# A change to a kernel

A Trainium2 kernel in raw Bass. Each change is traced through the code before it is run; then its result is given, and at the end why.

## The inputs

From the reference program:

~~~python
kernel_name = 'mk_gnn_ffn_d1_gnn_r8_ab3d14'
~~~

The reference program's inputs, by name, type and shape:

~~~text
x: float32 [12500, 256]
src: int32 [212500]
dst: int32 [212500]
L0_gnn_W: float32 [256, 256]
L0_gnn_att_src: float32 [4, 64]
L0_gnn_att_dst: float32 [4, 64]
L0_gnn_bias: float32 [256]
L0_gnn_ln_gamma: float32 [256]
L0_gnn_ln_beta: float32 [256]
L0_ffn_Wr: float32 [256, 8]
L0_ffn_br: float32 [8]
L0_ffn_W1: float32 [8, 256, 512]
L0_ffn_b1: float32 [8, 512]
L0_ffn_W2: float32 [8, 512, 256]
L0_ffn_b2: float32 [8, 256]
L0_ffn_gamma: float32 [256]
L0_ffn_beta: float32 [256]
~~~

## The kernel

This version passes the check below. Parts that the changes do not touch are left out, as marked.

~~~python
from contextlib import ExitStack
import math
import concourse.bass as bass
from concourse import mybir
F32 = mybir.dt.float32
BF16 = mybir.dt.bfloat16
I16 = mybir.dt.int16
I32 = mybir.dt.int32
U32 = mybir.dt.uint32
ALU = mybir.AluOpType
ACT = mybir.ActivationFunctionType
X = mybir.AxisListType.X
P = 128
TILES = 14
# ... lines 15 to 20 stand in the diff
PAIR_RING = 4
TOP16 = (1 << 15) - 1
NEG_SLOPE, LN_EPS, DEN_EPS = 0.2, 1e-5, 1e-16
# ... lines 24 to 27 left out
def sizes(N, E):
    chunks = -(-E // CHUNK)
# ... lines 30 to 34 left out
class At:
    def __init__(self, k, mul, off):
        self.k, self.mul, self.off = k, mul, off
    def number(self, lead=0):
        return self.k * self.mul + (self.off + lead)
    def slot(self, lead=0, ring=None):
        return (self.off + lead) % (ring or self.mul)
    def landed(self, dmas, lead=0, ring=None):
        ring = ring or self.mul
        return self.k * (16 * dmas * (self.mul // ring)) + 16 * dmas * ((self.off + lead) // ring + 1)
class Ticks:
    def __init__(self, sem, names, back):
        self.sem, self.names, self.back, self.at = sem, names.split(), back, 0
        assert len(set(self.names)) == len(self.names)
    def mark(self, name, ins):
        assert self.names[self.at % len(self.names)] == name, (name, self.names[self.at % len(self.names)])
        self.at += 1
        ins.then_inc(self.sem, 1)
    def value(self, name, at, lead=0):
        n = len(self.names)
        return at.k * (n * at.mul) + ((at.off + lead + self.back) * n + self.names.index(name) + 1)
    def wait(self, eng, name, at, lead=0):
        eng.wait_ge(self.sem, self.value(name, at, lead))
    def skip(self, eng, names, at):
        i = self.names.index(names[0])
        assert self.names[i:i + len(names)] == list(names) and self.at % len(self.names) == i
        eng.wait_ge(self.sem, self.value(names[0], at) - 1)
        eng.sem_inc(self.sem, len(names))
        self.at += len(names)
    def credit(self, eng, ahead=(), rounds=0):
        full = self.back - (rounds or bool(ahead))
        self.at = self.names.index(ahead[0]) if ahead else 0
        eng.sem_inc(self.sem, len(self.names) * full + self.at)
    def rest(self, eng, ahead, then=None):
        n, a = self.names.index(then[0]) if then else len(self.names), self.at
        assert self.names[a - len(ahead):a] == list(ahead)
        if a < n:
            eng.wait_ge(self.sem, len(self.names) * (self.back - 1) + a)
            eng.sem_inc(self.sem, n - a)
        self.at = n if then else 0
def build(nc, x, src_t, dst, W, att_src, att_dst, g_bias, g_gamma, g_beta, Wr, br, W1, b1, W2, b2,
          f_gamma, f_beta, out, N, E):
    D = x.shape[1]
    H, C = att_src.shape
    NE, _, F = W1.shape
    KD, KF = D // P, F // P
    chunks, STEPS, BLOCKS, GROUPS = sizes(N, E)
    HC1 = H * (C + 1)
    ONE, AS, AD = HC1, HC1 + 1, HC1 + 1 + H
    TW = AD + H
    R5 = 1 + H
    SR = R5 * TILES
    SHIFT, HAS = HC1, HC1 + H
    AW = HAS + 1
    SCHED = 256
# ... lines 90 to 99 left out
    with ExitStack() as ctx:
        def sb(name, shape, dt=F32):
            return ctx.enter_context(nc.sbuf_tensor(name, shape, dt))
        def sem(name):
            return ctx.enter_context(nc.semaphore(name))
# ... lines 105 to 110 stand in the diff
        iota_col = sb("iota_col", [P, 1])
        ones = sb("ones", [P, P])
        eps = sb("eps", [P, 1])
# ... lines 114 to 116 left out
        wx = sb("wx", [P, KD, D + 2 * H])
# ... lines 118 to 120 left out
        y1 = sb("y1", [P, PAIR_RING, 2, 2])
# ... lines 122 to 129 left out
        step_tab = sb("step_tab", [1, 2, SCHED], I32)
# ... lines 131 to 133 left out
        turn = sb("turn", [1, 3])
        idx = [sb(f"idx{i}", [P, TILES], I32) for i in range(RING)]
        dst_s = sb("dst_s", [SR, 2, P], I16)
# ... lines 137 to 142 stand in the diff
        oh_b = sb("oh_b", [P, TILES, P], BF16)
        ohT = sb("ohT", [P, 2, TILES, P + 2], BF16)
        wcur = sb("wcur", [P, 2, 2])
        node = sb("node", [P, 2])
        sel = sb("sel", [P, RING])
        mask = sb("mask", [P, RING])
        newseg = sb("newseg", [SR, 2, P + 1])
        pen = sb("pen", [SR, 2, P])
        asrc = sb("asrc", [P, SR])
# ... lines 152 to 166 left out
        we = sb("we", [P, TILES, H])
        acc = sb("acc", [P, AW])
        carry = sb("carry", [1, AW])
        r_t = sb("r_t", [1, 1])
        r_m = sb("r_m", [1, 2, H])
        r_d = sb("r_d", [1, 2 * H])
# ... lines 173 to 181 left out
        ln2 = sb("ln2", [P, 4])
# ... lines 183 to 196 left out
        ft = sb("ft", [P, QB])
        fv = sb("fv", [P, QB])
        fh = sb("fh", [P, QB])
# ... lines 200 to 205 stand in the diff
            return flat[:, at:at + math.prod(shape)].rearrange(
                f"p ({' '.join(names)}) -> p {' '.join(names)}", **dict(zip(names, shape)))
        n_in, n_row, n_xT = PAIR_RING * 2 * D, PAIR_RING * 2 * TW, 4 * KD * P
        x_in = part(flat_msg, 0, PAIR_RING, 2, D)
        row_out = part(flat_msg, n_in, PAIR_RING, 2, TW)
        xT = part(flat_msg, n_in + n_row, 2, 2, KD, P)
        w_att = part(flat_msg, n_in + n_row + n_xT, KD, 2, D)
        hT = part(flat_msg, 0, 2 * KF, GROUP)
        fxn = part(flat_msg, 2 * TILES * HC1 - 2 * QB * D, 2, QB, D)
        assert 2 * TILES * HC1 - 2 * QB * D >= max(TILES * HC1, 2 * KF * GROUP)
# ... lines 216 to 221 stand in the diff
        w2_sb = part(flat_rows, slot_size + n_w, 2, KF, D)
        fo = part(flat_rows, slot_size + 2 * n_w, 2, QB, D)
        fxT = part(flat_rows, 3 * slot_size, 2, KD, GROUP)
# ... lines 225 to 234 left out
        s_dst16 = sem("s_dst16")
        s_first_idx = sem("s_first_idx")
        s_idx = [sem(f"s_idx{i}") for i in range(RING)]
# ... lines 238 to 243 stand in the diff
        s_fb1 = sem("s_fb1")
        s_fw2 = sem("s_fw2")
        s_fx = [sem(f"s_fx{i}") for i in range(3)]
        s_stored = sem("s_stored")
        s_const = sem("s_const")
        s_pool = sem("s_pool")
# ... lines 250 to 252 left out
        s_nested = sem("s_nested")
        s_granted = sem("s_granted")
        s_dve_held = sem("s_dve_held")
        s_sp_held = sem("s_sp_held")
        s_turn = sem("s_turn")
        p1_pe = Ticks(sem("p1_pe"), "T* R0 R1", 4)
        p1_dve = Ticks(sem("p1_dve"), "xT* stats* mv*", 4)
        p1_act = Ticks(sem("p1_act"), "row0 lg0 row1 lg1 ln* rstd*", 4)
# ... lines 261 to 272 stand in the diff
        ROOT = "v vh seed sq0 t0 r0 sq1 t1 r1 sq2 t2 rstd".split()
        DVE3_A = ["st", "mv"] + ROOT + ["xn", "xT"]
        ROOT2 = [n + "'" for n in ROOT]
        HID = [f"h{i}" for i in range(2 * KF)]
        dve3 = Ticks(sem("dve3"), " ".join(DVE3_A) + " res b2 st2 mv2 " + " ".join(ROOT2) + " gam normed out", 2)
        act3 = Ticks(sem("act3"), " ".join(HID), 2)
        pe3 = Ticks(sem("pe3"), " ".join(HID) + " half xT out", 2)
        sp3 = Ticks(sem("sp3"), "stored", 3)
# ... lines 281 to 283 left out
        psS = bank[5]
        psT, psR, psM = bank[0][0:SR, 0:P], bank[0][:, P:P + SR], bank[0][:, P + SR:P + 4 * SR]
        psO = [bank[i][:, :].bitcast(BF16)[:, 0:TILES // 2 * P] for i in (1, 2)]
# ... lines 287 to 292 stand in the diff
        psY = [bank[i][:, :].rearrange("p (q d) -> p q d", d=D) for i in (6, 7)]
        N_ATT = 3
# ... lines 295 to 307 left out
        def head_cols(ap):
            return ap.rearrange("p (h c) -> p h c", h=H)
        def over(ap, n):
            return ap.unsqueeze(len(ap.shape)).to_broadcast([*ap.shape, n])
# ... lines 312 to 332 stand in the diff
        @block.sync
        def _(sp):
            sp.dma_start(wx[:, :, 0:D], W.rearrange("(k p) n -> p k n", p=P)).then_inc(s_w, 16)
# ... lines 336 to 351 left out
            sp.dma_start(wide, dst[0:P * EP].rearrange("(p e) -> p e", p=P)).then_inc(s_wide, 16)
# ... lines 353 to 367 left out
            def load_edges(at):
                slot = at.slot(1)
                c = sp.value_load(step_tab[0:1, 1, bass.ds(at.number(5), 1)], min_val=0, max_val=chunks - 1)
                sp.dma_start(idx[slot][:, :], src_t[bass.ds(c * P, P), :]).then_inc(s_idx[slot], 16)
            def load_dst(slot, c):
                sp.dma_start(dst_s[:, slot, :], dst16.rearrange("(t o e) -> t o e", o=1, e=P)
                             [bass.ds(c * TILES, TILES), :, :].to_broadcast([TILES, R5, P])).then_inc(s_dst[slot], 16)
                sp.dma_start(dst_b[:, slot, :], dst16.rearrange("(a e) -> a e", e=CHUNK)
                             [bass.ds(c, 1), :].to_broadcast([P, CHUNK])).then_inc(s_dst[slot], 16)
            def load_window(at, lead):
                slot = at.slot(lead)
# ... lines 379 to 388 stand in the diff
                    dve2.wait(sp, "ohT^", at)
                    hold(sp, s_sp_held)
                    load_dst(at.slot(0, 2), sp.value_load(step_tab[0:1, 1, bass.ds(at.number(4), 1)],
                                                          min_val=0, max_val=chunks - 1))
                if prev and at.off > 1:
                    sp.wait_ge(s_mid, at.k * (16 * RING) + 16 * (at.off - 1))
                    hold(sp, s_sp_held)
                sp2.skip(sp, ["stored"], at)
                if prev:
                    dve2.wait(sp, "xmid", at)
                    hold(sp, s_sp_held)
                    w = sp.value_load(step_tab[0:1, 0, bass.ds(at.number(-1), 1)], min_val=0, max_val=N)
# ... lines 401 to 407 stand in the diff
            sp.dma_start(dst16[0:P * EP].rearrange("(p e) -> p e", p=P), narrow).then_inc(s_dst16, 16)
            pairs(SCHED_AT[1], PAIRS // PAIR_RING * PAIR_RING)
            for at in each_pair(PAIRS // PAIR_RING * PAIR_RING, PAIRS):
                pair(at, False)
            total = steps_to_run(sp)
# ... lines 413 to 417 left out
                sp.wait_ge(s_tab[j], 16 * (len(range(j, PAIRS, PAIR_RING)) + 1))
                sp.wait_ge(s_x[j], 16 * len(range(j, LOADED, PAIR_RING)))
# ... lines 420 to 425 stand in the diff
                sp.dma_start(fx[:, at.slot(lead), :, :],
                             x_mid[bass.ds(at.number(lead) * GROUP, GROUP), :].rearrange("(q p) d -> p q d", p=P))\
                  .then_inc(s_fx[at.slot(lead)], 16)
            dve2.wait(sp, MSGS[-1], last, -2)
            hold(sp, s_sp_held)
            act2.wait(sp, "msgs", last, -2)
# ... lines 432 to 436 left out
            for slot in range(RING):
                for sem_, n in ((s_idx, (total + (RING + RING - 1 - slot)) // RING * 16),
                                (s_win, (total + (2 + RING - 1 - slot)) // RING * 32)):
                    sp.wait_ge(sem_[slot], n)
# ... lines 441 to 446 stand in the diff
            for i, e in enumerate(picked):
                sp.dma_start(w1_sb[:, i, :, :],
                             W1[bass.ds(e, 1), :, :].rearrange("o (k p) f -> p (o k) f", p=P)).then_inc(s_fw1[i], 16)
                sp.dma_start(b1_sb[:, i, :], b1[bass.ds(e, 1), :].rearrange("o (k p) -> p (o k)", p=P),
                             allow_slow_non_contiguous=True).then_inc(s_fb1, 16)
            for i, e in enumerate(picked):
                sp.dma_start(w2_sb[:, i, :, :],
                             W2[bass.ds(e, 1), :, :].rearrange("o (k p) f -> p (o k) f", p=P)).then_inc(s_fw2, 16)
                sp.dma_start(b2_sb[:, i, :], b2[bass.ds(e, 1), :].to_broadcast([P, D])).then_inc(s_fw2, 16)
            sp.wait_ge(s_mid, total * 16)
# ... lines 457 to 481 left out
        def _(pool):
# ... lines 483 to 485 left out
            pool.memset(eps[:, :], LN_EPS).then_inc(s_const, 1)
            pool.memset(zeros[:, :], 0.0).then_inc(s_const, 1)
            pool.memset(ident[:, :], 0.0).then_inc(s_const, 1)
# ... lines 489 to 491 left out
            pool.memset(row_out[:, :, :, :], 1.0).then_inc(s_pool, 1)
            pool.memset(newseg[:, :, :], 1.0).then_inc(s_pool, 1)
            pool.memset(acc[:, :], 1.0).then_inc(s_pool, 1)
            pool.memset(carry[:, :], 0.0).then_inc(s_pool, 1)
# ... lines 496 to 517 stand in the diff
                hold(pool, s_granted)
                dve2.wait(pool, MSGS[-1], at, -3)
                hold(pool, s_granted)
                if at.off > -1:
                    pool.wait_ge(s_turn, at.k * (2 * RING) + 2 * (at.off + 1))
# ... lines 523 to 529 stand in the diff
                    pool.indirect_dma_start(rows[:, slot, t, :], None, table,
                                            bass.IndirectOffsetOnAxis(ap=idx[slot][:, t:t + 1], axis=0),
                                            bounds_check=None, oob_is_err=False).then_inc(s_rows[slot], 16)
            walk(pool, total, gather)
            last = behind(total)[0]
            act2.wait(pool, "msgs", last, -3)
# ... lines 536 to 542 stand in the diff
            pe.wait_ge(s_const, 6)
            pe.wait_ge(s_w, 16)
            for k in range(KD):
                pe.matmul(psW[:, 0:D], ones[:, :], wx[:, k, 0:D], start=(k == 0), stop=(k == KD - 1))
            p1_pe.credit(pe, ahead=["T*"])
            def transpose_pair(at, lead):
                pe.wait_ge(s_x[at.slot(lead)], at.landed(1, lead))
                p1_dve.wait(pe, "xT*", at, lead - 3)
                for b in range(2):
                    for k in range(KD):
                        mm = pe.transpose(psX[(at.off + lead) % 2][:, b, k, :],
# ... lines 554 to 558 left out
            for k in range(KD):
                mm = pe.matmul(psW[:, D:], ones[:, :], wx[:, k, D:], start=(k == 0), stop=(k == KD - 1))
            mm.then_inc(s_once, 1)
            pe.wait_ge(s_setup, N_WX)
            def pair(at, more):
# ... lines 564 to 567 left out
                p1_dve.wait(pe, "xT*", at, -1)
                for b in range(2):
                    p1_act.wait(pe, ("lg0", "lg1")[b], at, -2)
                    for k in range(KD):
                        mm = pe.matmul(psH[at.off % 2 * 2 + b], xT[:, at.off % 2, b, k, :], wx[:, k, :],
# ... lines 573 to 584 left out
            for i in range(2):
                for half in range(2):
                    mm = pe.matmul(psS[:, i * SCHED + half * P:i * SCHED + (half + 1) * P], ones[:, :], s_diag[:, i, half, :],
                                   start=True, stop=True)
            mm.then_inc(s_once, 1)
            pairs(SCHED_AT[1], PAIRS // PAIR_RING * PAIR_RING)
            for at in each_pair(PAIRS // PAIR_RING * PAIR_RING, PAIRS):
                pair(at, at.number() < PAIRS - 1)
            p1_act.wait(pe, "lg1", each_pair(PAIRS - 1, PAIRS)[0])
# ... lines 594 to 604 stand in the diff
                            act2.wait(pe, "msgs0", at, lead)
                        elif t == TILES - ACT_TILES // 2:
                            act2.wait(pe, "msgs", at, lead)
                        elif t % 2 == 0 and t // 2 < len(MSGS):
                            dve2.wait(pe, MSGS[t // 2], at, lead)
                        mm = pe.matmul(psA, oh[:, of, t, :], msg[:, of, t, :], start=(t == 0), stop=(t == TILES - 1))
                    pe2.mark(name, mm)
                if ahead:
                    dve2.wait(pe, "LAST_LO*", at)
                    act2.wait(pe, "oh_b*", at)
                    for t in range(TILES):
                        mm = pe.matmul(psM[:, t * 3 * R5:(t + 1) * 3 * R5], oh_b[:, t, :],
# ... lines 617 to 620 left out
                if prev:
                    sums(range(EARLY, TILES), q, -1, "agg")
                else:
                    pe2.skip(pe, ["agg"], at)
# ... lines 625 to 630 stand in the diff
                    act2.wait(pe, "oh*", at)
                    for t in range(TILES):
                        ps, c = psO[2 * t // TILES], t % (TILES // 2) * P
# ... lines 634 to 640 stand in the diff
                        mm = pe.matmul(psE[:, t * 6 * H:(t + 1) * 6 * H], ohT[:, q, t, 0:P],
                                       adsh_p[:, :, :].rearrange("p a r -> p (a r)"), start=True, stop=True)
                    pe2.mark("expand*", mm)
                else:
                    pe2.skip(pe, ["expand*"], at)
                if own:
                    act2.wait(pe, "acc", at)
# ... lines 648 to 650 left out
                if prev:
                    act2.wait(pe, "lhs", at)
                    dve2.wait(pe, "mv_m", at, -1)
                    pe2.mark("router", pe.matmul(psZ, m_lhs[:, s:s + 1], x_o[:, s, 0:D + 1], start=False, stop=False,
# ... lines 655 to 660 stand in the diff
            walk(pe, total, step)
            last, over_last = behind(total)
            step(last, -2, 0)
            step(over_last, -2, -1)
            pe3.credit(pe, ahead=["xT"])
            def transpose_rows(at, lead):
                dve3.wait(pe, "xn", at, lead - 1)
                dve3.wait(pe, "xT", at, lead - 2)
                for k in range(KD):
                    for q in range(QB):
                        mm = pe.transpose(psF[k][:, q * P:(q + 1) * P],
                                          fxn[:, at.slot(lead), q, k * P:(k + 1) * P], ident[:, :])
                pe3.mark("xT", mm)
            def group(at):
                dve3.wait(pe, "xT", at, -1)
                for f in range(2 * KF):
# ... lines 677 to 682 left out
                    for k in range(KD):
                        mm = pe.matmul(u, w1_sb[:, e, k, fk * P:(fk + 1) * P], fxT[:, at.slot(), k, :],
# ... lines 685 to 688 left out
                for q in range(QB):
# ... lines 690 to 692 left out
                    for f in range(2 * KF):
# ... lines 694 to 696 left out
                        mm = pe.matmul(psY[q // 2][:, q % 2, :], hT[:, f, q * P:(q + 1) * P], w2_sb[:, e, fk, :],
                                       start=(f == 0), stop=(f == 2 * KF - 1))
                pe3.mark("out", mm)
            def last_group(at):
                n = QL * P
                dve3.wait(pe, "xT", at, -1)
                for f in range(2 * KF):
# ... lines 704 to 706 left out
                    for k in range(KD):
                        mm = pe.matmul(psU[f % len(psU)][:, 0:n], w1_sb[:, e, k, fk * P:(fk + 1) * P],
# ... lines 709 to 712 left out
                for q in range(QL):
                    for f in range(2 * KF):
# ... lines 715 to 717 left out
                        mm = pe.matmul(psY[q // 2][:, q % 2, :], hT[:, f, q * P:(q + 1) * P], w2_sb[:, e, fk, :],
# ... lines 719 to 722 left out
            fin_act.wait(pe, "lhs", fin)
# ... lines 724 to 726 left out
            for k in range(KD):
                mm = pe.matmul(bank[3][:, k:k + 1], zrow[0:1, k * P:(k + 1) * P], ones[0:1, 0:1], start=True, stop=True)
            mm.then_inc(s_once, 1)
            pe.wait_ge(s_setup, N_MEAN + 1)
            pe.wait_ge(s_fwr, 64)
            for k in range(KD):
                mm = pe.matmul(bank[4][0:1, 0:NE], zcol[:, k:k + 1], wr_sb[:, k, :], start=(k == 0), stop=(k == KD - 1))
            mm.then_inc(s_once, 1)
            pe.wait_ge(s_setup, N_TOP)
            pe.matmul(bank[5][:, 0:2], ones[0:1, :], rt[0:1, WTOP, 0:2], start=True, stop=True).then_inc(s_once, 1)
            pe.wait_ge(s_setup, N_TOP + 1)
            with pe.Fori(0, (GROUPS - 1) // 2) as k:
                for j in range(2):
                    group(At(k, 2, j))
            last_group(At(0, 2, GROUPS - 1))
        @block.scalar
# ... lines 743 to 754 stand in the diff
                p1_act.mark("ln*", act.activation(y1[:, s, :, 0], mv1[:, s, :, 1], ACT.Ln, bias=eps[:, 0:1]))
                p1_act.wait(act, "ln*", at, lead - 1)
                p1_act.mark("rstd*", act.activation(y1[:, s, :, 1], y1[:, s, :, 0], ACT.Exp, scale=-0.5))
# ... lines 758 to 773 left out
            with act.Fori(0, PAIRS // PAIR_RING) as k:
                for j in range(PAIR_RING):
# ... lines 776 to 786 stand in the diff
                        ins = act.activation(to[:, i * half:(i + 1) * half, :],
                                             psO[i].rearrange("p (t n) -> p t n", n=P), ACT.Copy)
                    return ins
                def messages(tiles, name):
                    for t in tiles:
                        for h in range(H):
                            ins = act.activation(head_cols(msg[:, s, t, :])[:, h, :],
                                                 head_cols(rows[:, at.slot(), t, 0:HC1])[:, h, :], ACT.Copy,
                                                 scale=we[:, t, h:h + 1])
                    act2.mark(name, ins)
                middle = TILES - ACT_TILES // 2
                if ahead:
                    pe2.wait(act, "turned^", at, -1)
                    pe2.wait(act, "nodemax*", at, -1)
# ... lines 801 to 803 left out
                if own:
                    dve2.wait(act, "DMIN", at)
# ... lines 806 to 809 left out
                if before:
                    pe2.wait(act, "carry", at, -1)
# ... lines 812 to 814 left out
                if own:
                    act2.wait(act, "we_act", at)
                    messages(range(TILES - ACT_TILES, middle), "msgs0")
# ... lines 818 to 824 stand in the diff
                else:
                    act2.skip(act, ["asrc^"], at)
                if own:
# ... lines 828 to 830 left out
                if prev:
                    dve2.wait(act, "r_d", at)
                    act2.mark("rexp", act.activation(r_f[:, :], r_d[:, :], ACT.Exp))
                    pe2.wait(act, "agg", at)
                    dve2.wait(act, "num3", at, -1)
                    pe2.wait(act, "carry", at, -1)
                    act2.mark("acc", act.activation(acc[:, 0:HC1], psA, ACT.Copy))
                    act2.wait(act, "rexp", at)
                    act2.wait(act, "carry", at)
                    for h in range(H):
                        ins = act.activation(head_cols(r_c[:, :])[:, h, :], head_cols(carry[:, 0:HC1])[:, h, :],
                                             ACT.Copy, scale=r_f[:, h:h + 1])
                    act2.mark("carried", ins)
                else:
                    act2.skip(act, ["rexp", "acc", "carried"], at)
                if ahead:
                    pe2.wait(act, "agg", at)
# ... lines 848 to 853 stand in the diff
                    dve2.wait(act, "mv_m", at, -1)
                    act2.mark("ln2", act.activation(ln2[:, 2:3], x_o[:, s, D + 1:D + 2], ACT.Ln, bias=eps[:, 0:1]))
                    act2.wait(act, "ln2", at)
                    act2.mark("y2", act.activation(ln2[:, 3:4], ln2[:, 2:3], ACT.Exp, scale=-0.5))
                    act2.wait(act, "y2", at)
                    pe2.wait(act, "router", at, -1)
                    act2.mark("lhs", act.activation(m_lhs[:, s:s + 1], mask[:, at.slot(-2):at.slot(-2) + 1], ACT.Copy,
                                                    scale=ln2[:, 3:4]))
                    dve2.wait(act, "mv", at)
                    act2.mark("ln1", act.activation(ln2[:, 0:1], mv2[:, 1:2], ACT.Ln, bias=eps[:, 0:1]))
                    act2.wait(act, "ln1", at)
# ... lines 865 to 871 left out
            dve2.wait(act, "mv_m", over_last)
            fin_act.mark("ln2", act.activation(ln2[:, 2:3], x_o[:, 0, D + 1:D + 2], ACT.Ln, bias=eps[:, 0:1]))
            fin_act.wait(act, "ln2", fin)
            fin_act.mark("y2", act.activation(ln2[:, 3:4], ln2[:, 2:3], ACT.Exp, scale=-0.5))
            fin_act.wait(act, "y2", fin)
            pe2.wait(act, "router", over_last)
            fin_act.mark("lhs", act.activation(m_lhs[:, 0:1], mask[:, 2:3], ACT.Copy, scale=ln2[:, 3:4]))
            for n in N_EXP:
                act.wait_ge(s_setup, n)
                act.activation(rt[:, 13, :], rt[:, 14, :], ACT.Exp).then_inc(s_exp, 1)
            act3.credit(act)
            def group(at, n):
                for f in range(2 * KF):
# ... lines 885 to 888 left out
                    act3.mark(HID[f], act.activation(hT[:, f, 0:n], psU[f % len(psU)][:, 0:n], ACT.Gelu,
                                                     bias=b1_sb[:, e, fk:fk + 1]))
# ... lines 891 to 896 left out
        def _(dve):
# ... lines 898 to 902 left out
            def prepare(at, lead):
# ... lines 904 to 908 left out
                for b in range(2):
                    ins = dve.bn_stats(st1[:, s, b, :], x_in[:, s, b, :])
# ... lines 911 to 914 left out
                for b in range(2):
                    ins = dve.bn_aggr(mv1[:, s, b, :], st1[:, s, b, :])
# ... lines 917 to 994 left out
            with dve.Fori(SCHED_AT[1] // PAIR_RING + 1, PAIRS // PAIR_RING) as k:
                for j in range(PAIR_RING):
                    prepare(At(k, PAIR_RING, j), 1)
            for p in range(PAIRS // PAIR_RING * PAIR_RING, PAIRS - 1):
                prepare_next(p)
# ... lines 1000 to 1010 stand in the diff
                    if on:
                        dve2.mark(name, make())
                    else:
                        dve2.skip(dve, [name], at)
# ... lines 1015 to 1020 left out
                def message(name):
                    t = 2 * MSGS.index(name)
                    mark(own, name, lambda: dve.tensor_tensor(
# ... lines 1024 to 1029 stand in the diff
                    pe2.wait(dve, "expand*", at, -1)
                mark(own, "EDGE_V", lambda: dve.tensor_reduce(
                    edge_v[:, :, :], psE.rearrange("p (t a r) -> p t r a", a=3, r=2 * H), X, ALU.add))
# ... lines 1033 to 1041 left out
                pe2.wait(dve, "carry", at, -2)
# ... lines 1043 to 1045 left out
                act2.wait(dve, "we_act", at, -1)
                mark(own, "D", lambda: dve.tensor_tensor(le[:, :, :], ze[:, :, :], edge_v[:, :, H:], ALU.subtract))
                act2.wait(dve, "lhs", at, -1)
# ... lines 1049 to 1052 left out
                if ahead:
                    pe2.wait(dve, "lastT^", at, -1)
                    pe2.wait(dve, "nodemax*", at, -1)
# ... lines 1056 to 1061 left out
                if own:
                    act2.wait(dve, "we", at)
                    pe2.wait(dve, "agg", at, -1)
                for name in MSGS[:4]:
                    message(name)
                if prev:
                    act2.wait(dve, "carry", at)
# ... lines 1069 to 1072 left out
                mark(prev, "r_sc", lambda: dve.tensor_scalar(r_sc, carry[:, SHIFT:HAS], r_t[:, 0:1], None, ALU.add))
                if far:
                    dve.wait_ge(s_dst[s], at.landed(2, 2, 2))
# ... lines 1076 to 1078 left out
                mark(prev, "r_mn", lambda: dve.tensor_tensor(r_mn, r_sc, adsh[0:1, q4, H:], ALU.max))
                done("wcur^")
                mark(far, "node^", lambda: dve.tensor_tensor(node[:, s:s + 1], iota_col[:, :], wcur[:, s, 0:1], ALU.add))
                done("r_mn")
                mark(prev, "r_d1", lambda: dve.tensor_tensor(r_d[:, 0:H], r_sc, r_mn, ALU.subtract))
# ... lines 1084 to 1089 stand in the diff
                    node_v[:, :, :], psM.rearrange("p (t a r) -> p t r a", a=3, r=R5), X, ALU.add))
                if far:
                    pe2.wait(dve, "lastT^", at, -1)
# ... lines 1093 to 1101 left out
                if far:
                    pe2.wait(dve, "expand*", at, -1)
                    pe2.wait(dve, "turned^", at, -2)
                    done("node^")
                mark(far, "ohT0^", lambda: one_hots(0))
                done("MTILE*")
                mark(ahead, "MNODE*", lambda: dve.tensor_reduce(
                    mnode[:, :], mtile[:, :, :].rearrange("p t h -> p h t"), X, ALU.max))
# ... lines 1110 to 1115 stand in the diff
                done("MAXSELF*")
                mark(ahead, "ZN*", lambda: dve.tensor_tensor(zn[:, :], mnode[:, :], tab_w[:, n4, AD:TW], ALU.add))
                if prev:
                    act2.wait(dve, "acc", at)
# ... lines 1120 to 1137 left out
                if prev:
                    act2.wait(dve, "carried", at)
# ... lines 1140 to 1145 left out
                if prev:
                    act2.wait(dve, "wself", at)
# ... lines 1148 to 1189 left out
            def normalise(at, at3, lead):
# ... lines 1191 to 1193 left out
                for q in range(QB):
                    ins = dve.tensor_scalar(fxn[:, s, q, :], fx[:, at3.slot(lead), q, :], fmv[:, q, 0:1],
                                            ft[:, q:q + 1], ALU.subtract, ALU.mult)
                dve3.mark("xn", ins)
            def move_transposed(at, lead):
                s = at.slot(lead)
                pe3.wait(dve, "xT", at, lead - 1)
                for k in range(KD):
                    ins = dve.tensor_copy(fxT[:, s, k, :], psF[k])
                dve3.mark("xT", ins)
            def rstd_of(at, lead, names, rows_of, n_q):
                def own(name):
                    dve3.wait(dve, name, at, lead)
                for q in range(n_q):
                    ins = dve.bn_stats(fst[:, q, :], rows_of(q))
# ... lines 1209 to 1211 left out
                for q in range(n_q):
                    ins = dve.bn_aggr(fmv[:, q, :], fst[:, q, :])
# ... lines 1214 to 1229 left out
            def group(at, at3, n_q, more):
                s = at.slot()
                y = fo[:, s, 0:n_q, :]
                def own(name):
# ... lines 1234 to 1316 left out
def kernel(**inputs):
# ... lines 1318 to 1320 left out
    N, E = inputs["x"].shape[0], inputs["src"].shape[0]
    chunks, _, blocks, _ = sizes(N, E)
    padded = chunks * CHUNK
    host = {k: _np.ascontiguousarray(v) for k, v in inputs.items()}
    rows = _np.zeros(((blocks + ROWS_RING - 1) * P, host["x"].shape[1]), host["x"].dtype)
# ... lines 1326 to 1333 left out
    arrays.update((k, host[k]) for k in _WEIGHTS)
# ... lines 1335 to 1345 left out
~~~

## The check

Each version is built for the chip and then run in the instruction-level simulator with its race detector on. The run must end, and the outputs must be finite and agree with the reference within bounds. A version can fail by a data race, a semaphore race, a deadlock, NaN or inf, wrong values, a read of memory that it has not written, or a refusal by the build. The simulator fills memory that was never written with NaN and refuses most reads of bytes that still belong to an earlier tile.

## Change 1, to the kernel above

~~~diff
--- before.py
+++ after.py
@@ -15,6 +15,8 @@
 EARLY = 10
 ACT_TILES = 4
 CHUNK = TILES * P
+GATHERS = TILES - 1
+X_FIRST = 2 * GATHERS
 WALK = 6
 RING = 4
 ROWS_RING = 4
@@ -105,6 +107,7 @@
         bank = [ctx.enter_context(nc.psum_tensor(f"bank{i}", [P, 512], F32)) for i in range(8)]
         table = nc.dram_tensor("table", [BLOCKS * P, TW], F32, kind="Internal").ap()
         dst16 = nc.dram_tensor("dst16", [chunks * CHUNK], I16, kind="Internal").ap()
+        x_src = nc.dram_tensor("x_src", [chunks * P, D], F32, kind="Internal").ap()
         x_mid = nc.dram_tensor("x_mid", [XO_ROWS, D], F32, kind="Internal").ap()
         ident = sb("ident", [P, P])
         ident_b = sb("ident_b", [P, P], BF16)
@@ -137,6 +140,11 @@
         dst_b = sb("dst_b", [P, 2, CHUNK], I16)
         tab_w = sb("tab_w", [P, RING, TW])
         x_w = sb("x_w", [P, RING, D])
+        xe = sb("xe", [P, 2, D])
+        xeT = sb("xeT", [P, KD, P])
+        xst = sb("xst", [P, 6])
+        xmv = sb("xmv", [P, 2])
+        xln = sb("xln", [P, 2])
         rows = sb("rows", [P, RING, TILES, TW])
         msg = sb("msg", [P, 2, TILES, HC1])
         oh = sb("oh", [P, 2, TILES, P])
@@ -200,6 +208,7 @@
         fq = sb("fq", [P, QB])
         flat_msg = msg[:, :, :, :].rearrange("p a t c -> p (a t c)")
         flat_rows = rows[:, :, :, :].rearrange("p a t c -> p (a t c)")
+        flat_oh = oh[:, :, :, :].rearrange("p a t n -> p (a t n)")
         def part(flat, at, *shape):
             names = "abcd"[:len(shape)]
             assert at + math.prod(shape) <= flat.shape[1]
@@ -216,6 +225,9 @@
         slot_size, n_w = TILES * TW, 2 * KD * F
         EP = chunks * TILES
         wide = flat_rows[:, 0:EP].bitcast(I32)
+        x_idx = flat_oh[:, 0:EP].bitcast(I32)
+        assert 2 * EP <= GATHERS * TW
+        x_parts = [slice(i, min(i + GATHERS, chunks)) for i in range(0, chunks, GATHERS)]
         narrow = flat_rows[:, EP:2 * EP].bitcast(I16)[:, 0:EP]
         fx = part(flat_rows, 0, 3, QB, D)
         w1_sb = part(flat_rows, slot_size, 2, KD, F)
@@ -238,6 +250,10 @@
         s_dst = [sem(f"s_dst{i}") for i in range(2)]
         s_rows = [sem(f"s_rows{i}") for i in range(RING)]
         s_win = [sem(f"s_win{i}") for i in range(RING)]
+        s_xidx = [sem(f"s_xidx{i}") for i in range(2)]
+        s_xrow = [sem(f"s_xrow{i}") for i in range(RING - 1)]
+        s_xsrc = [sem(f"s_xsrc{i}") for i in range(RING - 1)]
+        s_xe = [sem(f"s_xe{i}") for i in range(2)]
         s_mid = sem("s_mid")
         s_fwr = sem("s_fwr")
         s_fw1 = [sem(f"s_fw1_{i}") for i in range(2)]
@@ -261,12 +277,12 @@
         MSGS = [f"msg{i}" for i in range((TILES - ACT_TILES) // 2)]
         dve2 = Ticks(sem("dve2"), """
             EDGE_V self_z ZE self_l LE SEL* D MASK* DMIN LAST_HI* LAST_R* LAST_MID* LAST_LO* msg0 msg1 msg2 msg3 r_t msg4
-            wcur^ r_sc newseg^ r_mn node^ r_d1 r_d pen^ NODE_V* RUNMAX^ NOHAS* LASTMAX^ MTILE* ohT0^ MNODE* AD* MAXSELF* ohT^ ZN*
+            wcur^ r_sc newseg^ r_mn node^ r_d1 r_d pen^ xstat NODE_V* RUNMAX^ NOHAS* LASTMAX^ MTILE* ohT0^ MNODE* AD* xvar MAXSELF* ohT^ ZN*
             accshift SHIFT* mergedshift HI* self_d REST* MID* merged0 merged1 LO* merged2 merged3 num0 num1 num2 num3 den rden
             biased0 biased1 biased2 biased3 st mv gam normed xmid st_m mv_m""", 6)
         FIRST_ROW = 6
-        act2 = Ticks(sem("act2"), """oh_b* we we_act carry msgs0 asrc^ msgs rexp acc carried oh* wself ln2 y2 lhs ln1 y1""", 6)
-        pe2 = Ticks(sem("pe2"), "nodemax* agg lT^ lastT^ turned^ expand* half router carry", 6)
+        act2 = Ticks(sem("act2"), """oh_b* we we_act carry msgs0 asrc^ msgs rexp acc carried oh* xrow xT xln xrstd wself ln2 y2 lhs ln1 y1""", 6)
+        pe2 = Ticks(sem("pe2"), "nodemax* agg lT^ xrow xT lastT^ turned^ expand* half router carry", 6)
         sp2 = Ticks(sem("sp2"), "stored", 6)
         fin = At(0, 1, 0)
         fin_act = Ticks(sem("fin_act"), "ln2 y2 lhs", 0)
@@ -287,6 +303,8 @@
         psE = bank[3][:, 0:3 * 2 * H * TILES]
         psA = bank[4][:, 0:HC1]
         psC, psZ = bank[5][0:1, 0:AW], bank[7][0:1, 0:D + 1]
+        psXT = [bank[5][:, 320:320 + P], bank[6][:, 328:328 + P]]
+        psXR = bank[6][:, 64:64 + D + H]
         psV = bank[6][:, 0:TILES * H].rearrange("p (t h) -> p t h", h=H)
         psF = [bank[i][:, :] for i in (0, 1)]
         psU = [bank[i][:, :] for i in (2, 3, 4, 5)]
@@ -312,21 +330,25 @@
         def hold(eng, counted):
             eng.sem_inc(counted, 1)
         def walk(eng, total, step, long=False):
-            for j in range(-2, 2):
-                step(At(0, RING, j), -j, 2)
+            for j in range(-4, 2):
+                step(At(0, RING, j), -j, 5)
             with eng.Fori(0, (STEPS - 3) // RING, WALK) as far:
                 with eng.If(far * RING + 3 < total):
                     with nc.Fori(far, far + WALK, engines=[eng.engine], hint_back_edge=long) as k:
                         with eng.If(k * RING + 3 < total):
                             for j in range(2, 2 + RING):
-                                step(At(k, RING, j), -2, 2)
+                                step(At(k, RING, j), -2, 5)
                     hold(eng, s_nested)
         def among(lo, hi):
-            return [lo <= lag <= hi for lag in (-2, -1, 0, 1, 2)]
+            return [lo <= lag <= hi for lag in (-2, -1, 0, 1, 2, 3, 4, 5)]
         def behind(total):
             return At(total // RING, RING, 2), At(total // RING, RING, 3)
         def each_pair(begin, end):
             return [At(p // PAIR_RING, PAIR_RING, p % PAIR_RING) for p in range(begin, end)]
+        def stored_x(eng):
+            for i in range(RING - 1):
+                eng.wait_ge(s_xsrc[i], 16 * len(x_parts[i::RING - 1]))
+                hold(eng, s_nested)
         def steps_to_run(eng):
             eng.wait_ge(s_setup, N_SETUP)
             return eng.value_load(tot_i[0:1, 0:1], min_val=3, max_val=STEPS)
@@ -379,10 +401,19 @@
                 w = sp.value_load(step_tab[0:1, 0, bass.ds(at.number(lead), 1)], min_val=0, max_val=N)
                 sp.dma_start(tab_w[:, slot, :], table[bass.ds(w, P), :]).then_inc(s_win[slot], 16)
                 sp.dma_start(x_w[:, slot, :], x[bass.ds(w, P), :]).then_inc(s_win[slot], 16)
+            def load_x(slot, c):
+                sp.dma_start(xe[:, slot, :], x_src[bass.ds(c * P, P), :]).then_inc(s_xe[slot], 16)
             def step(at, lo, hi):
-                before, prev, own, ahead, far = among(lo, hi)
+                before, prev, own, ahead, far, to_row, to_turn, to_load = among(lo, hi)
+                if to_load:
+                    dve2.wait(sp, "xstat", at, -1)
+                    hold(sp, s_sp_held)
+                    pe2.wait(sp, "xT", at, -1)
+                    hold(sp, s_sp_held)
+                    load_x(at.slot(5, 2), sp.value_load(step_tab[0:1, 1, bass.ds(at.number(5), 1)],
+                                                        min_val=0, max_val=chunks - 1))
                 if ahead:
-                    sp.wait_ge(s_rows[at.slot(1)], at.landed(TILES, 1))
+                    sp.wait_ge(s_rows[at.slot(1)], at.landed(GATHERS, 1))
                     hold(sp, s_sp_held)
                     load_edges(at)
                 if far:
@@ -401,7 +432,7 @@
                     sp.dma_start(x_mid[bass.ds(w, P), :], x_o[:, at.slot(-1, 2), 0:D]).then_inc(s_mid, 16)
                     if ahead:
                         load_window(at, 3)
-            sp2.credit(sp, rounds=2)
+            sp2.credit(sp, rounds=4)
             pairs(0, SCHED_AT[1])
             sp.wait_ge(s_narrow, 1)
             hold(sp, s_sp_held)
@@ -420,6 +451,8 @@
             sp.wait_ge(s_pad, 16 * (len(pads) - PAIR_RING))
             for j in range(RING):
                 load_window(At(0, RING, 0), j)
+            stored_x(sp)
+            load_x(0, sp.value_load(step_tab[0:1, 1, 0:1], min_val=0, max_val=chunks - 1))
             walk(sp, total, step)
             last, over_last = behind(total)
             def load_group(at, lead):
@@ -441,6 +474,8 @@
                     hold(sp, s_sp_held)
             for slot in range(2):
                 sp.wait_ge(s_dst[slot], (total + (2 + 2 - slot)) // 2 * 32)
+                hold(sp, s_sp_held)
+                sp.wait_ge(s_xe[slot], (total + (3 + 2 - slot)) // 2 * 16)
                 hold(sp, s_sp_held)
             sp.wait_ge(s_setup, N_TOP)
             picked = [sp.value_load(top_ii[0:1, i:i + 1], min_val=0, max_val=NE - 1) for i in range(2)]
@@ -496,22 +531,51 @@
             pool.memset(mask[:, :], 0.0).then_inc(s_pool, 1)
             pool.memset(x_o[:, :, :], 0.0).then_inc(s_pool, 1)
             pool.memset(turn[:, :], 0.0)
+            pool.memset(rows[:, :, GATHERS, :], 1.0).then_inc(s_pool, 1)
+            def gather_x(i):
+                slot, part = i % (RING - 1), x_parts[i]
+                if i >= RING - 1:
+                    pool.wait_ge(s_xsrc[slot], 16 * (i // (RING - 1)))
+                    hold(pool, s_granted)
+                for c in range(part.start, part.stop):
+                    pool.indirect_dma_start(flat_rows[:, bass.ds((slot + 1) * slot_size + (c - part.start) * D, D)], None, x,
+                                            bass.IndirectOffsetOnAxis(ap=x_idx[:, c * TILES + GATHERS:(c + 1) * TILES], axis=0),
+                                            bounds_check=None, oob_is_err=False).then_inc(s_xrow[slot], 16)
+            def store_x(i):
+                slot, part = i % (RING - 1), x_parts[i]
+                pool.wait_ge(s_xrow[slot], 16 * sum(p.stop - p.start for p in x_parts[slot:i + 1:RING - 1]))
+                hold(pool, s_granted)
+                pool.dma_start(x_src.rearrange("(q i) d -> q (i d)", i=chunks)[:, part.start * D:part.stop * D],
+                               flat_rows[:, bass.ds((slot + 1) * slot_size, (part.stop - part.start) * D)])                    .then_inc(s_xsrc[slot], 16)
+            pool.wait_ge(s_xidx[0], 16)
+            gather_x(0)
+            gather_x(1)
+            store_x(0)
             pool.wait_ge(s_wide, 16)
             pool.tensor_scalar(narrow, wide, float(TOP16), None, ALU.min).then_inc(s_narrow, 1)
+            pool.wait_ge(s_xidx[1], 16)
+            for i in range(2, len(x_parts) - 1):
+                gather_x(i)
+                store_x(i - 1)
             total = steps_to_run(pool)
             for j in range(RING):
                 c = pool.value_load(step_tab[0:1, 1, j:j + 1], min_val=0, max_val=chunks - 1)
                 pool.dma_start(idx[j][:, :], src_t[bass.ds(c * P, P), :]).then_inc(s_first_idx, 16)
+            gather_x(len(x_parts) - 1)
+            store_x(len(x_parts) - 2)
             pool.wait_ge(s_first_idx, 16 * RING)
             for j in range(RING):
                 pool.sem_inc(s_idx[j], 16)
             for j in range(PAIR_RING):
                 pool.wait_ge(s_tab[j], 16 * (len(range(j, PAIRS, PAIR_RING)) + 1))
             pool.wait_ge(s_dst16, 16)
+            store_x(len(x_parts) - 1)
             def gather(at, lo, hi):
                 slot = at.slot(1)
                 if not among(lo, hi)[3]:
                     return
+                if at.off + 1 == 1:
+                    stored_x(pool)
                 pool.wait_ge(s_idx[slot], at.landed(1, 1))
                 hold(pool, s_granted)
                 act2.wait(pool, "msgs", at, -3)
@@ -523,7 +587,7 @@
                     hold(pool, s_granted)
                 pe2.wait(pool, "expand*", at, -3)
                 pool.tensor_tensor(turn[:, 0:1], turn[:, 2:3], turn[:, 2:3], ALU.add).then_inc(s_turn, 1)
-                for t in range(TILES):
+                for t in range(GATHERS):
                     if t == FIRST_ROW:
                         pe2.wait(pool, "lT^", at, -2)
                         pool.tensor_tensor(turn[:, 1:2], turn[:, 2:3], turn[:, 2:3], ALU.add).then_inc(s_turn, 1)
@@ -536,7 +600,7 @@
             hold(pool, s_granted)
             dve2.wait(pool, MSGS[-1], last, -3)
             hold(pool, s_granted)
-            for t in range(TILES):
+            for t in range(GATHERS):
                 pool.dma_start(spare[0:1, t:t + 1], src_t[0:1, t:t + 1]).then_inc(s_rows[RING - 1], 16)
         @block.tensor
         def _(pe):
@@ -594,11 +658,11 @@
             pe.matmul(bank[7][0:1, 0:D], zeros[:, 0:1], zeros[:, :], start=True, stop=False, skip_group_check=True)
             pe.matmul(bank[7][0:1, D:D + 1], zeros[:, 0:1], zeros[:, 0:1], start=False, stop=False,
                       skip_group_check=True)
-            pe2.credit(pe, rounds=2)
+            pe2.credit(pe, rounds=4)
             total = steps_to_run(pe)
             def step(at, lo, hi):
                 s, q = at.slot(0, 2), at.slot(-1, 2)
-                before, prev, own, ahead, far = among(lo, hi)
+                before, prev, own, ahead, far, to_row, to_turn, to_load = among(lo, hi)
                 def sums(tiles, of, lead, name):
                     for t in tiles:
                         if t == TILES - ACT_TILES:
@@ -625,6 +689,27 @@
                 if far:
                     act2.wait(pe, "asrc^", at)
                     pe2.mark("lT^", pe.matmul(psT, asrc[:, :], ident[:, :], start=True, stop=True))
+                else:
+                    pe2.skip(pe, ["lT^"], at)
+                if to_row:
+                    dve2.wait(pe, MSGS[-1], at)
+                    act2.wait(pe, "xT", at, -1)
+                    for k in range(KD):
+                        mm = pe.matmul(psXR, xeT[:, k, :], wx[:, k, 0:D + H], start=(k == 0), stop=(k == KD - 1))
+                    pe2.mark("xrow", mm)
+                else:
+                    pe2.skip(pe, ["xrow"], at)
+                if to_turn:
+                    pe.wait_ge(s_xe[at.slot(4, 2)], at.landed(1, 4, 2))
+                    dve2.wait(pe, MSGS[-1], at)
+                    act2.wait(pe, "carry", at)
+                    act2.wait(pe, "xT", at, -1)
+                    for k in range(KD):
+                        mm = pe.transpose(psXT[k], xe[:, at.slot(4, 2), k * P:(k + 1) * P], ident[:, :])
+                    pe2.mark("xT", mm)
+                else:
+                    pe2.skip(pe, ["xT"], at)
+                if far:
                     dve2.wait(pe, "LASTMAX^", at)
                     pe2.mark("lastT^", pe.matmul(psR, lastmax[:, :], ident[0:SR, 0:SR], start=True, stop=True))
                     dve2.wait(pe, "ohT^", at)
@@ -634,7 +719,7 @@
                         mm = pe.transpose(ps[:, c:c + P], ohT[:, s, t, 0:P], ident_b[:, :])
                     pe2.mark("turned^", mm)
                 else:
-                    pe2.skip(pe, ["lT^", "lastT^", "turned^"], at)
+                    pe2.skip(pe, ["lastT^", "turned^"], at)
                 if ahead:
                     dve2.wait(pe, "LO*", at)
                     for t in range(TILES):
@@ -655,6 +740,7 @@
                                                  skip_group_check=True))
                     dve2.wait(pe, "merged3", at)
                     act2.wait(pe, "carry", at)
+                    act2.wait(pe, "xT", at)
                     pe2.mark("carry", pe.matmul(psC, sel[:, at.slot(-1):at.slot(-1) + 1], acc[:, :], start=True, stop=True))
                 else:
                     pe2.skip(pe, ["router", "carry"], at)
@@ -743,12 +829,16 @@
         def _(act):
             for i, v in enumerate((att_src, att_dst)):
                 act.dma_start(att[:, i, :], v.rearrange("(a h) c -> a (h c)", a=1).to_broadcast([P, D])).then_inc(s_att, 16)
+            cut = X_FIRST * TILES
+            for i, c in enumerate((slice(0, cut), slice(cut, EP))):
+                act.dma_start(x_idx[:, c], src_t[0:chunks * P, :].rearrange("(q i) t -> q (i t)", i=chunks)[:, c])\
+                   .then_inc(s_xidx[i], 16)
             act.preload_act_table_set("natural_log_exp_and_others")
             p1_act.credit(act, ahead=["ln*", "rstd*"])
             act.wait_ge(s_const, 6)
             for i, (r, n) in enumerate(pads):
                 act.dma_start(x_mid[r:r + n, :], zeros[0:n, :]).then_inc(s_tab[i] if i < PAIR_RING else s_pad, 16)
-            act.wait_ge(s_pool, 6)
+            act.wait_ge(s_pool, 7)
             def pair_rstd(at, lead):
                 s = at.slot(lead)
                 p1_dve.wait(act, "mv*", at, lead - 1)
@@ -776,11 +866,12 @@
                     pair(At(k, PAIR_RING, j), True)
             for at in each_pair(PAIRS // PAIR_RING * PAIR_RING, PAIRS):
                 pair(at, at.number() < PAIRS - 1)
-            act2.credit(act, rounds=2)
+            act2.credit(act, rounds=4)
+            stored_x(act)
             total = steps_to_run(act)
             def step(at, lo, hi):
                 s, q = at.slot(0, 2), at.slot(-1, 2)
-                before, prev, own, ahead, far = among(lo, hi)
+                before, prev, own, ahead, far, to_row, to_turn, to_load = among(lo, hi)
                 def copy_one_hots(to):
                     half = TILES // 2
                     for i in range(2):
@@ -818,7 +909,8 @@
                 else:
                     act2.skip(act, ["msgs0"], at)
                 if far:
-                    act.wait_ge(s_rows[at.slot(2)], at.landed(TILES, 2))
+                    act.wait_ge(s_rows[at.slot(2)], at.landed(GATHERS, 2))
+                    act2.wait(act, "xrow", at, -1)
                     pe2.wait(act, "lT^", at, -1)
                     act2.mark("asrc^", act.activation(asrc[:, :].rearrange("p (t r) -> p t r", r=R5),
                                                       rows[:, at.slot(2), :, ONE:AD], ACT.Copy))
@@ -848,6 +940,26 @@
                     act2.mark("oh*", copy_one_hots(oh[:, q, :, :]))
                 else:
                     act2.skip(act, ["oh*"], at)
+                if to_row:
+                    row13 = rows[:, at.slot(3), GATHERS, :]
+                    pe2.wait(act, "xrow", at)
+                    act2.wait(act, "xrstd", at, -1)
+                    act.activation(head_cols(row13[:, 0:HC1])[:, :, 0:C], head_cols(psXR[:, 0:D]), ACT.Copy,
+                                   scale=xln[:, 1:2])
+                    act2.mark("xrow", act.activation(row13[:, AS:AD], psXR[:, D:D + H], ACT.Copy, scale=xln[:, 1:2]))
+                else:
+                    act2.skip(act, ["xrow"], at)
+                if to_turn:
+                    pe2.wait(act, "xT", at)
+                    for k in range(KD):
+                        ins = act.activation(xeT[:, k, :], psXT[k], ACT.Copy)
+                    act2.mark("xT", ins)
+                    dve2.wait(act, "xvar", at)
+                    act2.mark("xln", act.activation(xln[:, 0:1], xmv[:, 1:2], ACT.Ln, bias=eps[:, 0:1]))
+                    act2.wait(act, "xln", at)
+                    act2.mark("xrstd", act.activation(xln[:, 1:2], xln[:, 0:1], ACT.Exp, scale=-0.5))
+                else:
+                    act2.skip(act, ["xT", "xln", "xrstd"], at)
                 if prev:
                     dve2.wait(act, "self_d", at)
                     act2.mark("wself", act.activation(ws[:, :], zs[:, :], ACT.Exp))
@@ -1000,11 +1112,11 @@
             dve.wait_ge(s_aff, 48)
             total = steps_to_run(dve)
             link(dve.tensor_copy(ident_b[:, :], ident[:, :]))
-            dve2.credit(dve, rounds=2)
+            dve2.credit(dve, rounds=4)
             def step(at, lo, hi):
                 s, q = at.slot(0, 2), at.slot(-1, 2)
                 s4, q4, n4 = at.slot(), at.slot(-1), at.slot(1)
-                before, prev, own, ahead, far = among(lo, hi)
+                before, prev, own, ahead, far, to_row, to_turn, to_load = among(lo, hi)
                 def done(name, lead=0):
                     dve2.wait(dve, name, at, lead)
                 def mark(on, name, make):
@@ -1024,6 +1136,24 @@
                         msg[:, s, t:t + 2, :].rearrange("p t (h c) -> p t h c", h=H),
                         rows[:, s4, t:t + 2, 0:HC1].rearrange("p t (h c) -> p t h c", h=H),
                         over(psV[:, t:t + 2, :], C + 1), ALU.mult))
+                def row_stats():
+                    if to_turn:
+                        dve.wait_ge(s_xe[at.slot(4, 2)], at.landed(1, 4, 2))
+                    mark(to_turn, "xstat", lambda: dve.bn_stats(xst[:, :], xe[:, at.slot(4, 2), :]))
+                def row_variance():
+                    done("xstat")
+                    hold(dve, s_dve_held)
+                    act2.wait(dve, "xln", at, -1)
+                    hold(dve, s_dve_held)
+                    mark(to_turn, "xvar", lambda: dve.bn_aggr(xmv[:, :], xst[:, :]))
+                if lo > 2:
+                    i, j = dve2.names.index("xstat"), dve2.names.index("xvar")
+                    dve2.skip(dve, dve2.names[:i], at)
+                    row_stats()
+                    dve2.skip(dve, dve2.names[i + 1:j], at)
+                    row_variance()
+                    dve2.skip(dve, dve2.names[j + 1:], at)
+                    return
                 r_sc, r_mn = r_m[:, 0, :], r_m[:, 1, :]
                 pr, part = psR.rearrange("p (t r) -> p t r", r=R5), [last_p[:, :, i, :] for i in range(3)]
                 if own:
@@ -1084,6 +1214,7 @@
                 mark(prev, "r_d", lambda: dve.tensor_tensor(r_d[:, H:], adsh[0:1, q4, H:], r_mn, ALU.subtract))
                 done("newseg^")
                 mark(far, "pen^", lambda: dve.tensor_scalar(pen[:, s, :], newseg[:, s, 0:P], -BIG, None, ALU.mult))
+                row_stats()
                 if ahead or far:
                     pe2.wait(dve, "lT^", at)
                 mark(ahead, "NODE_V*", lambda: dve.tensor_reduce(
@@ -1110,6 +1241,7 @@
                 if ahead:
                     dve.wait_ge(s_win[n4], at.landed(2, 1))
                 mark(ahead, "AD*", lambda: dve.tensor_copy(adsh[:, n4, 0:H], tab_w[:, n4, AD:TW]))
+                row_variance()
                 done("MNODE*")
                 mark(ahead, "MAXSELF*", lambda: dve.tensor_tensor(mnode[:, :], mnode[:, :], tab_w[:, n4, AS:AD], ALU.max))
                 mark(far, "ohT^", lambda: one_hots(1))
~~~

### Trace

1. Hunks in order.
 - Constants `GATHERS = 13` and `X_FIRST = 26`; DRAM `x_src`; SBUF `xe`, `xeT`, `xst`, `xmv`, `xln`.
 - `x_idx` over `oh`; `x_parts`; semaphores `s_xidx`, `s_xrow`, `s_xsrc`, `s_xe`.
 - Tick names: `xstat`, `xvar` (DVE); `xrow`, `xT`, `xln`, `xrstd` (ACT); `xrow`, `xT` (PE).
 - PSUM: `psXT` in banks 5 and 6, `psXR` in bank 6.
 - `walk` starts at -4; `among` has eight lags; credits use `rounds=4`.
 - SP: `load_x` and its end waits. Pool: memset of row 13, `gather_x`, `store_x`, 13 gathers per step.
 - PE: `xrow` and `xT` blocks, and a wait before `carry`. ACT: index loads, `xrow`, `xT`, `xln`, `xrstd`. DVE: `row_stats`, `row_variance`, early return.

2. Space. `xe` is 2·D·4 and `xeT` KD·128·4; with D = 256 that is 2048 + 1024 bytes plus about 40. The growth is near 3 KiB per partition and the total cannot be formed from the printed lines. Ten semaphores are added, and the full count cannot be formed either.

3. Is `x_idx` aligned with `x_src`? The index load uses `"(q i) t -> q (i t)"` with i = chunks, and the store uses `"(q i) d -> q (i d)"`, so row q·chunks+i matches on both sides. Chunks 0 to 25 lie below `cut = 26*14` and serve parts 0 and 1 behind `s_xidx[0]`; later parts follow `s_xidx[1]`. `oh` is overwritten by ACT's `copy_one_hots`, and `stored_x(act)` precedes the walk. That closes the reuse.

4. Do the staging slots hit row 13? `gather_x` writes from `(slot + 1) * slot_size` for at most 13·D words, and 13·D < 13·TW, so row 13 of slots 1 to 3 survives; slot 0 keeps `wide` and `narrow` under `2 * EP <= GATHERS * TW`. Pool's gathers reach slot 1 first at off 0, where `stored_x(pool)` waits. Row 13's unwritten columns are the memset 1.0, and ACT waits `s_pool` 7. Slot reuse waits `s_xsrc` at 16·(i//3). Closed.

5. Tick arithmetic. `back` is 6 and `rounds=4` credits 2 rounds. At step -4, `(off + back) * n` = 2n, which agrees. DVE at steps -4 and -3 (`lo` 4 and 3) marks or skips every name in order, then returns.

6. `xe` trips. Chunk 0 is loaded before the walk into slot 0. Step -4 turns `slot(4,2)` = 0 and loads `slot(5,2)` = 1. Step -3 loads slot 0 after waiting `xstat` and `xT` of step -4, its two readers. Counts: `landed(1,4,2)` at -4 is 16, at -3 is 16 on the other slot, and at -2 is 32. The end wait `(total + 5 - slot)//2 * 16` counts chunks below total+4, the same extent as the `s_idx` end wait. Closed.

7. Row values. `xrow` at step s uses `xeT` from `xT` at s-1 and `xln[:,1]` from `xrstd` at s-1. `psXR` is 256+H columns: D features, then the H source scores, written to heads and `AS:AD`. The slot is `at.slot(3)`, and the far step next uses `slot(2)` behind `act2.wait(act, "xrow", at, -1)`. The number matches.

8. Bank 5. `psC` holds columns 0 to 264 and `psXT[0]` columns 320 to 447. Before `xT`, PE waits `act2.wait(pe, "carry", at)`, which ends ACT's read of `psC`. Before the next `carry` matmul, PE waits `act2.wait(pe, "xT", at)`, which ends ACT's read of `psXT[0]`. Bytes are disjoint, so these waits guard the bank. Closed for bank 5.

9. Bank 6 against DVE. `psV` holds 14·H columns. PE waits `MSGS[-1]` at the same step before both `xrow` and `xT`, so DVE's printed reads of `psV` are over. ACT's work of the next step comes after its `xT` here, which waits PE's `xT`.

10. Bank 6 between `psXR` and `psXT[1]`. With H = 4, `psXR` is columns 64 to 323, while `psXT[1]` is columns 328 to 455 of the same bank, on all 128 partitions. Take a middle step with both `to_row` and `to_turn`. PE issues two `psXR` matmuls, marks `xrow`, then reaches the transposes. Its waits there are `s_xe[at.slot(4, 2)]`, `MSGS[-1]` at s, ACT `carry` at s and ACT `xT` at s-1.

11. Do any of these imply that ACT has finished reading `psXR`? ACT's order within a step is `carry`, `msgs0`, `asrc^`, `msgs`, `rexp`, `acc`, `carried`, `oh*`, `xrow`, `xT`. ACT `carry` at s precedes `xrow` at s, and `xT` at s-1 is a step earlier. `MSGS[-1]` is also waited before the matmul, so it cannot follow ACT's read. `s_xe` for chunk s+4 comes from SP's load at s-1, which waits DVE `xstat` and PE `xT` of s-2. None follows ACT `xrow` at s.

12. On the other side, ACT waits `pe2.wait(act, "xrow", at)` and then reads `psXR[:, 0:D]` and `psXR[:, D:D + H]`. PE `xrow` is marked on the second matmul, so ACT's reads become ready exactly as PE is free to run the k=0 transpose into bank 5 and the k=1 transpose into bank 6. ACT waits for PE `xT` only after the `xrow` block. So the k=1 write and ACT's two reads are unordered.

13. Does bank sharing matter with disjoint columns? The Trainium skill's PSUM page says two engines touching one bank and quadrant at once raise `PSUM_COLLISION`, even at disjoint columns, and that the hardware does not arbitrate. Both accesses span all four quadrants. The first trip with both is step -3 (`lo` 3: lags 3 and 4 on), and every walked step up to the last repeats it.

14. Remaining hazards. `xeT` is rewritten by ACT `xT` at s after PE `xT` at s, so after PE's `xrow` reads. `psXR` is rewritten at s+1 after ACT `xT` at s. `xst` is rewritten after `xvar`, and `xmv` after ACT `xln` at s-1. For a cycle: ACT `xln` needs DVE `xvar`, whose printed preceding DVE waits need PE `lT^` at s and earlier-step values. None is seen.

15. Weighing: the indexing, counts and slot reuse close, and no certain value fault appears. The unordered pair in bank 6, the PE transpose into `psXT[1]` against ACT's `psXR` reads, stands on every step that turns and forms rows. The forecast is a PSUM bank race reported by the detector, first around step -3.

Verdict before the run: it fails with a data race (chance of passing: 14 in 100).

### Result

The version failed with a data race.

~~~text
PsumBankConflict: PSUM bank conflict (core 0): Activation READ(bank6) and the earlier PE WRITE(bank6) both use PSUM bank 6, partitions 0-31, and nothing orders them: the earlier instruction is PE instruction #418 and engine Activation is only synchronized with PE instructions through #416.
Prior Instruction I-3170 :  PE Matmult out=[dt.float32@bank6_set+328:[[512, 128], [1, 128]]] in=[dt.float32@ident_set:[[128, 128], [1, 128]], dt.float32@xe_set+384:[[512, 128], [1, 128]]] start_tensor_calc=True stop_tensor_calc=True is_transpose=True tile_size=(128, 128) tile_position=(0, 0)  update:S[pe2]++1
Current Instruction I-4661 : ACT Activation wait:S[act2]>=57 out=[dt.float32@rows_set+3497:[[15064, 128], [65, 4], [1, 64]]] in=[dt.float32@bank6_set+64:[[512, 128], [1, 256]], 0, dt.float32@xln_set+1:[[2, 128], [1, 1]], 0] func=ActivationFunctionType.Copy 
~~~

## Trying a fix

Step 12 found it. In bank 6, PE #418, the k=1 transpose to column 328, marks `xT`; Activation's read from column 64 knows PE only through #416, `xrow`. Its `act2>=57` is `xrstd` of step -4, so this is step -3. PE must await ACT `xrow` before the transposes.

~~~diff
--- before.py
+++ after.py
@@ -702,4 +702,5 @@
                 if to_turn:
                     pe.wait_ge(s_xe[at.slot(4, 2)], at.landed(1, 4, 2))
+                    act2.wait(pe, "xrow", at)
                     dve2.wait(pe, MSGS[-1], at)
                     act2.wait(pe, "carry", at)
~~~

ACT marks `xrow` on the second of its two `psXR` reads, so the wait puts both before either transpose. ACT reaches that mark with PE `xrow`, `agg` and earlier-step values, none of them PE `xT`, so no cycle is seen; at step -4 the skip supplies the count. No count or space changes. The risk is a left-out wait or a later bank or slot fault which the early stop at step -3 hid. Chance of passing: 72 in 100.

The patched version passed the check.

The run confirms that the patch cures the fault in the simulator; the version was not run on a chip. The k = 0 transpose, in bank 5, also loses its overlap with ACT's reads. "PE must await" is too strong: ACT could wait for PE `xT` before reading `psXR`. The forecast's list of what ACT needs leaves out same-step DVE marks, such as `dve2.wait(act, "r_d", at)`.

## Why change 1 failed

The Trainium skill's PSUM page decides the case: two engines may not access one bank in the same quadrant at once, and disjoint columns do not help. Before the change the printed step code had only `psV` in bank 6 and no PE write there, so no PE write to that bank needed ordering against an ACT read in the printed steps. On a chip the page says that such a collision raises an error and that a colliding read mostly returns wrong data; not run.

The trace in hindsight. The forecast was right, by the true cause. Steps 10 to 12 decided it: both tiles in bank 6, no PE wait that follows ACT's `xrow`, and no ACT wait on PE `xT` before the read. Step 13 holds too: the conflict came in step -3, the first that both turns and forms rows.

Step 14 is inexact in its list of DVE waits before `xvar`: besides PE `lT^` at s, DVE also waits for ACT marks of the same step, in `act2.wait(dve, "we", at)` and `act2.wait(dve, "carry", at)`. Both marks come before `xln` in ACT's order, so the conclusion that no cycle is seen stands. Steps 2 and 14 rested on left-out lines for space, semaphore count and cycles; the patched version, which keeps those buffers and semaphores, settles them for the simulator.

To carry over. When a change adds a tile to a PSUM bank, check that every two accesses to that bank by different engines in the same quadrant are ordered, in either direction; disjoint columns do not separate them. Here the reader of the first tile can wait for the write of the second, or the writer for that read.
